# A change to a kernel

A Trainium2 kernel in raw Bass. Each change is traced through the code before it is run; then its result is given, and at the end why.

## The inputs

The reference program's inputs, by name, type and shape:

~~~text
x: float32 [32, 64, 256]
cond_256: float32 [32, 64]
mask_SxS_bk1: bool [64, 64]
L0_cond_Wq: float32 [256, 256]
L0_cond_Wk: float32 [256, 256]
L0_cond_Wv: float32 [256, 256]
L0_cond_Wo: float32 [256, 256]
L0_cond_rms_scale: float32 [256]
L0_cond_Wc: float32 [512, 64]
L0_cond_bc: float32 [512]
L0_ffn_router_w: float32 [8, 256]
L0_ffn_w1: float32 [8, 1024, 256]
L0_ffn_b1: float32 [8, 1024]
L0_ffn_w2: float32 [8, 256, 1024]
L0_ffn_b2: float32 [8, 256]
L1_cond_rms_w: float32 [256]
L1_cond_wg_W: float32 [256, 8]
L1_cond_wg_b: float32 [8]
L1_cond_gg_W: float32 [64, 8]
L1_cond_gg_b: float32 [8]
L1_cond_W1: float32 [8, 256, 512]
L1_cond_b1: float32 [8, 512]
L1_cond_W2: float32 [8, 512, 512]
L1_cond_b2: float32 [8, 512]
L1_cond_W3: float32 [8, 512, 256]
L1_cond_b3: float32 [8, 256]
L1_ffn_norm_w: float32 [256]
L1_ffn_wq: float32 [256, 2048]
L1_ffn_keys: float32 [8, 64, 2, 128]
L1_ffn_expert_down: float32 [4096, 256]
L1_ffn_expert_up: float32 [4096, 256]
~~~

## The kernel

This version passes the check below. Parts that the changes do not touch are left out, as marked.

~~~python
from contextlib import ExitStack
import numpy as np
import concourse.bass as bass
from concourse import mybir
F32 = mybir.dt.float32
BF16 = mybir.dt.bfloat16
U32 = mybir.dt.uint32
I32 = mybir.dt.int32
U8 = mybir.dt.uint8
ALU = mybir.AluOpType
ACT = mybir.ActivationFunctionType
AX = mybir.AxisListType
P = 128
BATCH, SEQ, D = 32, 64, 256
TOK = BATCH * SEQ
NT = TOK // P
KD = D // P
# ... lines 18 to 24 left out
PE_N = PKEYS * PKEYS
# ... lines 26 to 30 left out
NC, G2, SUB = PE_N // P, 2 * P, 16
GROUPS = TOK // G2
SPLIT = 4
PART = PE_N // SPLIT
# ... lines 35 to 50 left out
def memory(nc, root):
# ... lines 52 to 54 left out
    m.banks = root.enter_context(nc.psum_tensor("banks", [P, 8, 512], F32))
# ... lines 56 to 81 left out
    m.rows_in = nc.dram_tensor("rows_in", [TOK, D], F32, kind="Internal").ap()
    m.rows_out = nc.dram_tensor("rows_out", [GT * P, D], F32, kind="Internal").ap()
# ... lines 84 to 102 left out
    m.before = sb("before", [P, NT, NE])
# ... lines 104 to 131 left out
    m.wq, m.wk, m.wv, m.wo = (carve(KD, D) for _ in range(4))
    m.xt = [carve(KD, 512) for _ in range(2)]
    m.qt = [carve(KD, 512) for _ in range(2)]
    m.kt = [carve(KD, 512) for _ in range(2)]
    m.kbd = [carve(KD, 8, SEQ) for _ in range(2)]
# ... lines 137 to 140 left out
    m.vbd = [[carve(8, 2 * DH) for _ in range(2)] for _ in range(3)]
# ... lines 142 to 157 left out
    m.hid = carve(NC, G2)
    m.hidf = m.hid.rearrange("p c t -> p (c t)")
# ... lines 160 to 162 left out
    m.downT = carve(KD, PE_N)
    m.up = carve(NC, D)
    m.wkey = carve(KD, 2 * PH * PKEYS)
    m.xnT = carve(KD, TOK)
    m.iotax = carve(P * SUB // 2).bitcast(BF16).rearrange("p (a t) -> p a t", t=SUB)
    attf = m.att[:, :, :].rearrange("p n d -> p (n d)")
    m.lo, m.hi, m.hw = [], [], []
    for n in range(2):
        o = n * 2048
        m.lo.append(attf[:, o:o + 1024].bitcast(BF16).rearrange("p (a t) -> p a t", t=SUB))
        m.hi.append(attf[:, o + 1024:o + 1280].bitcast(BF16).rearrange("p (a t) -> p a t", t=SUB))
        m.hw.append(attf[:, o + 1280:o + 2048].bitcast(BF16).rearrange("p (m a t) -> p m a t", m=3, t=SUB))
    m.sims, m.rest = [m.ht[0][:, :], m.tokens4[:, :]], m.ht[1][:, :]
# ... lines 176 to 193 left out
    m.prod2 = m.rest.bitcast(BF16).rearrange("p (m n) -> p m n", m=16)
# ... lines 195 to 204 left out
ld_wq ld_wkvo ld_xt0 ld_xt1 ld_mask ld_x ld_small ld_w0 ld_w1 ld_rows ld_bias ld_keys ld_down ld_up
# ... lines 206 to 216 left out
sims_done sims_copied sims_taken packs_ready packs_turned w_copied turn_copied rest_taken kept hot_ready g_done weighed_hid
hid_done gelu_done out0_done out1_done out_added ld_store
# ... lines 219 to 286 left out
    banks, ident = m.banks, m.ident
# ... lines 288 to 374 left out
def attention_dve(e, m, s, own):
    banks = m.banks
# ... lines 377 to 398 left out
    def values(i):
        for bb in range(2):
# ... lines 401 to 407 left out
            for par in range(2):
                half = slice(par * SEQ, (par + 1) * SEQ)
                q = e.tensor_copy(m.vbd[i % 3][bb][half, :, par * DH:(par + 1) * DH],
                                  banks[half, vb, 0:P].rearrange("p (h d) -> p h d", h=8))
# ... lines 412 to 472 left out
    banks = m.banks
# ... lines 474 to 531 left out
    banks = m.banks
# ... lines 533 to 563 left out
    banks = m.banks
# ... lines 565 to 609 left out
    banks, score = m.banks, m.logit
# ... lines 611 to 690 left out
    banks = m.banks
# ... lines 692 to 719 left out
def experts0_pe(e, m, s):
    banks = m.banks
# ... lines 722 to 728 left out
    def outputs(j):
        x = expert_of(e, m, j)
        by = B_Y + j % 2
        e.wait_ge(s["h_gelu"], j + 1)
        if j > 1:
            e.wait_ge(s["ys_ready"], j - 1)
        for c in range(F0 // P):
            q = e.matmul(banks[:, by, 0:D], m.ht[j % 2][:, c * P:(c + 1) * P], m.weights[:, bass.ds(x * REG + 2048 + c * D, D)],
                         start=(c == 0), stop=(c == F0 // P - 1))
        q.then_inc(s["y_done"], 1)
# ... lines 739 to 741 left out
    for j in range(GT):
# ... lines 743 to 747 left out
        for half in range(2):
            for c in range(4 * half, 4 * half + 4):
                for k in range(KD):
                    q = e.matmul(banks[:, B_H + 2 * (j % 2) + half, (c % 4) * P:(c % 4 + 1) * P], w[:, k, c * P:(c + 1) * P],
# ... lines 752 to 757 left out
        else:
            outputs(j - 1)
    outputs(GT - 1)
def experts0_dve(e, m, s, own):
    banks = m.banks
# ... lines 763 to 767 left out
    def outputs(j):
        x = expert_of(e, m, j)
        e.wait_ge(s["y_done"], j + 1)
        if j > 1:
            e.wait_ge(s[f"st_ys{j % 2}"], 16 * (j // 2))
        e.tensor_tensor(m.ys[j % 2][:, :], banks[:, B_Y + j % 2, 0:D], m.ybias_f[:, bass.ds(x * D, D)], ALU.add).then_inc(s["ys_ready"], 1)
    e.wait_ge(s["tiles_ready"], 1)
    inputs(0)
    for j in range(GT):
# ... lines 777 to 782 left out
        if j > 0:
            outputs(j - 1)
    outputs(GT - 1)
def experts0_act(e, m, s):
    banks = m.banks
    for j in range(GT):
# ... lines 789 to 792 left out
        for c in range(8):
            if c % 4 == 0:
                e.wait_ge(s["h_done"], 2 * j + c // 4 + 1)
            q = e.activation(m.ht[n][:, c * P:(c + 1) * P], banks[:, B_H + 2 * n + c // 4, (c % 4) * P:(c % 4 + 1) * P],
                             ACT.Gelu, bias=m.bcol[:, n, c:c + 1])
# ... lines 798 to 863 left out
    banks = m.banks
# ... lines 865 to 907 left out
    banks, score = m.banks, m.logit
# ... lines 909 to 936 left out
def experts1_pe(e, m, s):
    banks = m.banks
# ... lines 939 to 947 left out
    def hidden(j, bank, src, chunks, offset, done):
        w = m.first1[j % FIRST1][:, offset:offset + chunks * M1].rearrange("p (k f) -> p k f", k=chunks)
        for c in range(M1 // P):
            for k in range(chunks):
                q = e.matmul(banks[:, bank, c * P:(c + 1) * P], w[:, k, c * P:(c + 1) * P], src(k),
                             start=(k == 0), stop=(k == chunks - 1))
        q.then_inc(s[done], 1)
# ... lines 955 to 957 left out
    for j in range(GT + 2):
        n, m1, m2 = j % 2, (j - 1) % 2, (j - 2) % 2
        if j < GT:
# ... lines 961 to 964 left out
            hidden(j, A_H1 + n, lambda k: m.xnt[:, n, k, :], KD, 0, "h1_done")
# ... lines 966 to 969 left out
            if j == 2:
                e.wait_ge(s["ld_w1"], 16 * NE)
            e.wait_ge(s["h2_relu"], j - 1)
            if j >= 4:
                e.wait_ge(s["ys1_ready"], j - 3)
            for c in range(M1 // P):
                q = e.matmul(banks[:, A_Y + m2, 0:D], m.ht[m2][:, M1 + c * P:M1 + (c + 1) * P],
                             m.weights[:, bass.ds(x * REG + 3072 + c * D, D)], start=(c == 0), stop=(c == M1 // P - 1))
            q.then_inc(s["y1_done"], 1)
        if 1 <= j <= GT:
            e.wait_ge(s["h1_relu"], j)
            if j > 2:
                e.wait_ge(s["h2_relu"], j - 2)
            hidden(j - 1, A_H2 + m1, lambda k: m.ht[m1][:, k * P:(k + 1) * P], M1 // P, 1024, "h2_done")
def experts1_dve(e, m, s, own):
    banks = m.banks
    def inputs(j):
        e.wait_ge(s["xb_turned"], j + 1)
        if j > 1:
            e.wait_ge(s["h1_done"], j - 1)
        e.tensor_copy(m.xnt[:, j % 2, :, :].rearrange("p c t -> p (c t)"), banks[:, A_X, 0:D]).then_inc(s["xbt_copied"], 1)
    e.wait_ge(s["tiles_ready"], 2)
    inputs(0)
    for j in range(GT + 2):
        n, m1, m2 = j % 2, (j - 1) % 2, (j - 2) % 2
        if j < GT:
            x = expert_of(e, m, j)
            if j > 1:
                e.wait_ge(s["h1_relu"], j - 1)
                e.wait_ge(s["h2_relu"], j - 1)
            e.tensor_copy(m.bcol[:, n, 0:4], m.m1f[:, bass.ds(x * 4, 4)])
            e.tensor_copy(m.bcol[:, n, 4:8], m.m2f[:, bass.ds(x * 4, 4)]).then_inc(s["bcol1_ready"], 1)
            if j + 1 < GT:
                inputs(j + 1)
        if j >= 2:
            x = expert_of(e, m, j - 2)
            e.wait_ge(s["y1_done"], j - 1)
            if j == 2:
                e.wait_ge(s["ld_bias"], 16)
            if j >= 4:
                e.wait_ge(s[f"st_ys{m2}"], 16 * (YS_STORES[m2] + (j - 2) // 2))
            e.tensor_tensor(m.ys[m2][:, :], banks[:, A_Y + m2, 0:D], m.ybias_f[:, bass.ds(x * D, D)], ALU.add
                            ).then_inc(s["ys1_ready"], 1)
        if 1 <= j <= GT:
            e.wait_ge(s["h2_done"], j)
            e.wait_ge(s["bcol1_ready"], j)
            if j > 2:
                e.wait_ge(s["y1_done"], j - 2)
            for c in range(4):
                q = e.tensor_scalar(m.ht[m1][:, M1 + c * P:M1 + (c + 1) * P], banks[:, A_H2 + m1, c * P:(c + 1) * P],
                                    m.bcol[:, m1, 4 + c:5 + c], 0.0, ALU.add, ALU.max)
            q.then_inc(s["h2_relu"], 1)
def experts1_act(e, m, s):
    banks = m.banks
    for j in range(GT):
        n = j % 2
        e.wait_ge(s["h1_done"], j + 1)
        e.wait_ge(s["bcol1_ready"], j + 1)
        if j > 1:
            e.wait_ge(s["h2_done"], j - 1)
        for c in range(4):
            q = e.activation(m.ht[n][:, c * P:(c + 1) * P], banks[:, A_H1 + n, c * P:(c + 1) * P], ACT.Relu, bias=m.bcol[:, n, c:c + 1])
        q.then_inc(s["h1_relu"], 1)
def load_first1(e, m, s, io, j):
    x, w = expert_of(e, m, j), m.first1[j % FIRST1]
    e.dma_start(w[:, 0:1024].rearrange("p (c f) -> p c f", c=KD),
                io["W1"][bass.ds(x, 1), :, :].rearrange("o (c p) f -> p (o c) f", p=P)).then_inc(s[f"ld_second{j % FIRST1}"], 16)
    e.dma_start(w[:, 1024:3072].rearrange("p (c f) -> p c f", c=M1 // P),
                io["W2"][bass.ds(x, 1), :, :].rearrange("o (c p) f -> p (o c) f", p=P)).then_inc(s[f"ld_second{j % FIRST1}"], 16)
def experts1_sp(e, m, s, io):
    e.wait_ge(s["tiles_ready"], 2)
    for j in range(FIRST1):
        load_first1(e, m, s, io, j)
    for j in range(GT):
        if FIRST1 <= j + FIRST1 - 1 < GT and j > 0:
            e.wait_ge(s["h2_done"], j)
            load_first1(e, m, s, io, j + FIRST1 - 1)
        if j == 2 * NT - 1:
            e.wait_ge(s["y1_done"], 2 * NT)
            e.dma_start(m.wqp, io["wqp"]).then_inc(s["ld_keys"], 16)
# ... lines 1050 to 1059 stand in the diff
    e.wait_ge(s["ld_keys"], 32)
    e.wait_ge(s["xbt_copied"], GT)
    e.wait_ge(s["h1_relu"], GT)
    e.wait_ge(s["h2_relu"], GT)
    for c in range(KD):
        for half in range(2):
            for g in range(8):
                q = e.matmul(banks[:, 2 * c + half, g * PKEYS:(g + 1) * PKEYS], m.wqp[:, half * 8 + g, c * P:(c + 1) * P],
                             m.keyp[:, half * 8 + g, :], start=True, stop=True)
            q.then_inc(s["wkey_done"], 1)
    e.wait_ge(s["ys1_ready"], GT)
    for i in range(NT):
        if i == 4:
            for half in range(4):
                similar_pe(e, m, s, half // 2, half % 2)
        e.wait_ge(s["scaled_n"], i + 1)
        if i > 1:
            e.wait_ge(s["xn_ready"], i - 1)
        for c in range(KD):
            q = e.transpose(banks[:, 4 + i % 2, c * P:(c + 1) * P], m.att[:, i, c * P:(c + 1) * P], m.ident[:, :])
        q.then_inc(s["n_turned"], 1)
def norms_act(e, m, s):
    for c in range(KD):
        for half in range(2):
            e.wait_ge(s["wkey_done"], 2 * c + half + 1)
            e.copy(m.wkey[:, c, half * 512:(half + 1) * 512], m.banks[:, 2 * c + half, :]).then_inc(s["wkey_copied"], 1)
    for n in range(2):
        e.wait_ge(s[f"st_ys{n}"], 2 * 16 * YS_STORES[n])
    def group(q):
        root_act(e, s, m.rms[:, 4 * q:4 * q + 4], 3 + q)
        for i in range(4 * q, 4 * q + 4):
            e.wait_ge(s["n_turned"], i + 1)
            for c in range(KD):
                x = e.activation(m.xnT[:, c, i * P:(i + 1) * P], m.banks[:, 4 + i % 2, c * P:(c + 1) * P],
                                 ACT.Copy, scale=m.normw[:, c:c + 1])
            x.then_inc(s["xn_ready"], 1)
    for i in range(NT):
        e.wait_ge(s["mixed"], NT + i + 1)
        if i > 1:
            e.wait_ge(s["squared"], 2 * NT + i - 1)
        e.activation(m.ys[i % 2][:, :], m.att[:, i, :], ACT.Square, accum_out=m.ssq[:, i:i + 1]).then_inc(s["squared"], 1)
        if i % 4 == 0 and i:
            group(i // 4 - 1)
            if i == 4:
                for half in range(4):
                    similar_act(e, m, s, half // 2, half % 2)
    group(NT // 4 - 1)
def norms_dve(e, m, s, own, selection):
    e.tensor_copy(m.gate[:, :, :], m.top8[:, :, 0:TOPK])
    def edges():
        e.wait_ge(s["y1_done"], GT)
        for k in range(16):
            e.memset(m.ta[:, k, :], float(FIRST[k]))
            e.memset(m.tm[:, k, :], float(k))
            e.memset(m.td[:, k, :], float(FIRST[k] - FIRST[k - 1]) if k else 0.0).then_inc(*own.up())
        e.wait_ge(own.sem, own.n)
    def group(q):
        e.wait_ge(s["squared"], 2 * NT + 4 * q + 4)
        scale_sums_dve(e, s, m.rms[:, 4 * q:4 * q + 4], m.ssq[:, 4 * q:4 * q + 4], 1e-5, own)
        invert_dve(e, s, m.rms[:, 4 * q:4 * q + 4], 3 + q, own)
        for i in range(4 * q, 4 * q + 4):
            e.tensor_scalar(m.att[:, i, :], m.att[:, i, :], m.rms[:, i:i + 1], None, ALU.mult).then_inc(s["scaled_n"], 1)
    edges()
    for i in range(NT):
        mix_landed(e, s, i, 0, 1)
        e.tensor_scalar(m.att[:, i, :], m.mixb2[(2 * i) % 8], m.gate[:, i, 0:1], None, ALU.mult).then_inc(*own.up())
        e.wait_ge(own.sem, own.n)
        mix_landed(e, s, i, 1, 1)
        e.scalar_tensor_tensor(m.att[:, i, :], m.mixb2[(2 * i + 1) % 8], m.gate[:, i, 1:2], m.att[:, i, :], ALU.mult, ALU.add
                               ).then_inc(s["mixed"], 1)
# ... lines 1130 to 1136 stand in the diff
        e.wait_ge(s["mixed"], NT + i + 1)
        o = c % SPLIT * PART
        if c < SPLIT:
            e.dma_start(m.downT[:, :, o:o + PART], io["downT"][:, o:o + PART].rearrange("(k p) n -> p k n", p=P)
                        ).then_inc(s["ld_down"], 16)
        else:
            e.dma_start(m.up[:, o // P:(o + PART) // P, :], io["up"][o:o + PART, :].rearrange("(c p) n -> p c n", p=P)
                        ).then_inc(s["ld_up"], 16)
def iotax_pool(e, m, s):
    e.wait_ge(s["y1_done"], GT)
    e.iota(m.iotax, [[1, P], [0, SUB]], base=0, channel_multiplier=0, allow_small_or_imprecise_dtypes=True).then_inc(s["iotax_ready"], 1)
def similar_pe(e, m, s, i, half):
    k = 2 * i + half
    if k == 0:
        e.wait_ge(s["wkey_copied"], 4)
    else:
        e.wait_ge(s["sims_copied"], k)
    e.wait_ge(s["xn_ready"], i + 1)
    for c in range(KD):
        q = e.matmul(m.banks[:, B_SIM, :], m.xnT[:, c, i * P:(i + 1) * P], m.wkey[:, c, half * 512:(half + 1) * 512],
                     start=(c == 0), stop=(c == KD - 1))
    q.then_inc(s["sims_done"], 1)
def similar_act(e, m, s, i, half):
    e.wait_ge(s["sims_done"], 2 * i + half + 1)
    if i > 1:
        e.wait_ge(s["sims_taken"], i - 1)
    e.copy(m.sims[i % 2][:, half * 512:(half + 1) * 512], m.banks[:, B_SIM, :]).then_inc(s["sims_copied"], 1)
def select_dve(e, m, s, own, i):
    def top16(vals, idxs, src, spare):
        n = src.shape[1]
        first, marked, second = [], [], []
        for g in range(n):
            e.max(vals(g)[:, 0:8], src[:, g, :]).then_inc(*own.up())
            first.append(own.n)
            yield
        for g in range(n):
            e.wait_ge(own.sem, first[g])
            e.max_index(idxs(g)[:, 0:8], vals(g)[:, 0:8], src[:, g, :])
            yield
        for g in range(n):
            e.match_replace(spare[:, g, :], vals(g)[:, 0:8], src[:, g, :], -3e38).then_inc(*own.up())
            marked.append(own.n)
            yield
        for g in range(n):
            e.wait_ge(own.sem, marked[g])
            e.max(vals(g)[:, 8:16], spare[:, g, :]).then_inc(*own.up())
            second.append(own.n)
            yield
        for g in range(n):
            e.wait_ge(own.sem, second[g])
            q = e.max_index(idxs(g)[:, 8:16], vals(g)[:, 8:16], spare[:, g, :])
            if g < n - 1:
                yield
        q.then_inc(*own.up())
        yield
        return own.n
    e.wait_ge(s["sims_copied"], 2 * i + 2)
    picked = yield from top16(lambda g: m.top[:, g * 16:(g + 1) * 16], lambda g: m.topi[:, g * 16:(g + 1) * 16],
                              m.sims[i % 2].rearrange("p (g k) -> p g k", k=PKEYS), m.rest.rearrange("p (g k) -> p g k", k=PKEYS))
    e.wait_ge(own.sem, picked)
    tp = m.top.rearrange("p (h s r) -> p h s r", h=PH, s=2)
    for a0, na, nb in BLOCKS:
        sh = [P, PH, na, nb]
        q = e.tensor_tensor(m.cand[:, :, FIRST[a0]:FIRST[a0 + na]].rearrange("p h (a b) -> p h a b", a=na),
                            bcast(tp[:, :, 0, a0:a0 + na], "p h (a o) -> p h a o", sh, o=1),
                            bcast(tp[:, :, 1, 0:nb], "p h (o b) -> p h o b", sh, o=1), ALU.add)
    q.then_inc(*own.up())
    paired = own.n
    e.tensor_copy(m.key_f, m.topi).then_inc(s["sims_taken"], 1)
    e.wait_ge(s["sims_taken"], i + 1)
    kf = m.key_f.rearrange("p (h s m) -> p s m h", h=PH, s=2)
    for half in range(2):
        e.tensor_copy(m.di[:, half, 0, :], kf[:, half, 0, :])
        q = e.tensor_tensor(m.di[:, half, 1:16, :], kf[:, half, 1:16, :], kf[:, half, 0:15, :], ALU.subtract)
    q.then_inc(*own.up())
    e.wait_ge(own.sem, paired)
    picked = yield from top16(lambda h: m.w16[:, h * 16:(h + 1) * 16], lambda h: m.j16[:, h * 16:(h + 1) * 16], m.cand, m.cand2)
    e.wait_ge(own.sem, picked)
    turned = lambda a: a.rearrange("p (h r) -> p r h", h=PH)
    e.tensor_copy(m.jh.rearrange("p (r h) -> p r h", h=PH), turned(m.j16)).then_inc(*own.up())
    placed = own.n
    if i > 0:
        e.wait_ge(s["packs_turned"], i)
    e.tensor_scalar(m.packs[:, 0:P].rearrange("p (r h) -> p r h", h=PH), turned(m.w16), 0.0, None, ALU.max)
    by_rank = lambda a: a.rearrange("p m (r h) -> p m r h", h=PH)
    every_rank = lambda a: bcast(a, "p m (o h) -> p m o h", [P, 16, 16, PH], o=1)
    def compare(position, edge):
        e.tensor_tensor(by_rank(m.cmp), bcast(position, "p (o r h) -> p o r h", [P, 16, 16, PH], o=1, h=PH),
                        every_rank(edge), ALU.is_ge).then_inc(*own.up())
    def products(dst, steps):
        e.tensor_tensor(by_rank(dst), by_rank(m.cmp), every_rank(steps), ALU.mult).then_inc(*own.up())
        return own.n
    def halve(src, dst, w, ready):
        e.wait_ge(own.sem, ready)
        if w > 1:
            e.tensor_tensor(dst[:, 0:w, :], src[:, 0:2 * w:2, :], src[:, 1:2 * w:2, :], ALU.add).then_inc(*own.up())
        else:
            e.tensor_tensor(dst, src[:, 0, :], src[:, 1, :], ALU.add).then_inc(*own.up())
        return own.n
    yield
    e.wait_ge(own.sem, placed)
    compare(m.jh, m.ta)
    yield
    e.wait_ge(own.sem, own.n)
    b, k = products(m.prod, m.td), products(m.prod2, m.di[:, 0, :, :])
    yield
    b, k = halve(m.prod, m.sum8, 8, b), halve(m.prod2, m.cmp, 8, k)
    yield
    b, k = halve(m.sum8, m.prod, 4, b), halve(m.cmp, m.prod2, 4, k)
    yield
    b, k = halve(m.prod, m.sum8, 2, b), halve(m.prod2, m.cmp, 2, k)
    yield
    b, k = halve(m.sum8, m.bh, 1, b), halve(m.cmp, m.i1h, 1, k)
    yield
    e.wait_ge(own.sem, b)
    e.tensor_tensor(m.bh, m.jh, m.bh, ALU.subtract).then_inc(*own.up())
    column = own.n
    e.wait_ge(own.sem, k)
    e.tensor_scalar(m.q_h, m.i1h, float(PKEYS // 2), None, ALU.is_ge).then_inc(*own.up())
    upper = own.n
    yield
    e.wait_ge(own.sem, column)
    compare(m.bh, m.tm)
    compared = own.n
    e.wait_ge(own.sem, upper)
    e.scalar_tensor_tensor(m.packs[:, P:2 * P], m.q_h, -float(PKEYS // 2), m.i1h, ALU.mult, ALU.add)
    yield "chain"
    e.wait_ge(own.sem, compared)
    b = products(m.prod, m.di[:, 1, :, :])
    yield "chain"
    for src, dst, w in ((m.prod, m.sum8, 8), (m.sum8, m.prod, 4), (m.prod, m.sum8, 2), (m.sum8, m.i2h, 1)):
        b = halve(src, dst, w, b)
        yield "chain"
    e.wait_ge(own.sem, b)
    e.scalar_tensor_tensor(m.packs[:, 2 * P:3 * P], m.q_h, float(PKEYS), m.i2h, ALU.mult, ALU.add).then_inc(s["packs_ready"], 1)
def rest_parts_dve(e, m, s, own, i):
    wpart = m.wpart[i % 2]
    e.wait_ge(s["turn_copied"], i + 1)
    e.tensor_tensor(m.wres[:, 0, :], m.banks[:, B_TR, 0:P], wpart[:, 0, :], ALU.subtract).then_inc(s["rest_taken"], 1)
    yield
    e.wait_ge(s["rest_taken"], i + 1)
    e.tensor_copy(wpart[:, 1, :], m.wres[:, 0, :]).then_inc(*own.up())
    made = own.n
    yield
    e.wait_ge(own.sem, made)
    e.tensor_tensor(m.wres[:, 1, :], m.wres[:, 0, :], wpart[:, 1, :], ALU.subtract).then_inc(*own.up())
    made = own.n
    yield
    e.wait_ge(own.sem, made)
    e.tensor_copy(wpart[:, 2, :], m.wres[:, 1, :]).then_inc(s["kept"], 1)
def advance(work, n):
    for _ in range(n):
# ... lines 1289 to 1316 stand in the diff
        if i > 0:
            e.wait_ge(s["rest_taken"], i)
        for k in range(3):
            x = e.transpose(banks[:, B_TR, k * P:(k + 1) * P], m.packs[:, k * P:(k + 1) * P], m.ident[:, :])
        x.then_inc(s["packs_turned"], 1)
    def spread(i, k):
        n, step = k % 2, NS * i + k
        e.wait_ge(s["hot_ready"], step + 1)
        if step > 1:
            e.wait_ge(s["weighed_hid"], step - 1)
        for t in range(SUB):
            for part in range(3):
# ... lines 1329 to 1385 stand in the diff
        cols = slice(k * SUB, (k + 1) * SUB)
        one = lambda a, w: bcast(a, "p (o t) -> p o t", [P, w, SUB], o=1)
        e.wait_ge(s["kept"], i + 1)
        if step == 0:
            e.wait_ge(s["iotax_ready"], 1)
            e.wait_ge(s["n_turned"], NT)
        elif step > 1:
            e.wait_ge(s["g_done"], step - 1)
        e.tensor_tensor(m.hi[n], m.iotax[:, 0:NC, :], one(m.turn[i % 2][:, 0, cols], NC), ALU.is_equal).then_inc(*own.up())
        e.tensor_tensor(m.lo[n], m.iotax, one(m.turn[i % 2][:, 1, cols], P), ALU.is_equal)
        e.wait_ge(own.sem, own.n)
        e.tensor_tensor(m.hw[n], bcast(m.hi[n], "p (o a) t -> p o a t", [P, 3, NC, SUB], o=1),
                        bcast(m.wpart[i % 2][:, :, cols], "p m (o t) -> p m o t", [P, 3, NC, SUB], o=1), ALU.mult
                        ).then_inc(s["hot_ready"], 1)
# ... lines 1400 to 1441 stand in the diff
        e.wait_ge(s["out_added"], i + 1)
        e.dma_start(out[i * P:(i + 1) * P, :], m.x_sb[:, i, :]).then_inc(s["ld_store"], 16)
    e.wait_ge(s["ld_store"], 16 * NT)
def build(nc, io, out):
    with ExitStack() as root:
        m, s = memory(nc, root), semaphores(nc, root)
        dve, act, pool = Own(s["dve_own"]), Own(s["act_own"]), Own(s["pool_own"])
        smalls = loads_sp(nc.sync, m, s, io)
        def pool_program(e):
            constants_pool(e, m, s, pool)
            experts0_pool(e, m, s)
            mix_pool(e, m, s, m.mixb, 0)
            experts1_pool(e, m, s)
            mix_pool(e, m, s, m.mixb2, 1)
            iotax_pool(e, m, s)
        def sp_program(e):
            attention_sp(e, m, s, io)
            store_rows_sp(e, m, s, m.att, "att_modulated", 0)
            e.wait_ge(s["logits_done"], NT)
            for x in range(NE - NA, NE):
                load_last0(e, m, s, io, x)
            experts0_sp(e, m, s, io)
            mix0_sp(e, m, s, io)
            experts1_sp(e, m, s, io)
            norms_sp(e, m, s, io)
            keyed_sp(e, m, s, out)
        def pe_program(e):
            attention_pe(e, m, s)
            modulation_pe(e, m, s, smalls)
            route_pe(e, m, s, 0)
            experts0_pe(e, m, s)
            gating_pe(e, m, s)
            route_pe(e, m, s, 1)
            experts1_pe(e, m, s)
            norms_pe(e, m, s)
            keyed_pe(e, m, s)
        def dve_program(e):
            attention_dve(e, m, s, dve)
            modulation_dve(e, m, s, dve)
            route_dve(e, m, s, 0, dve)
            gates0_dve(e, m, s, dve)
            experts0_dve(e, m, s, dve)
            mix0_dve(e, m, s, dve)
# ... lines 1485 to 1493 stand in the diff
            gates0_act(e, m, s)
            experts0_act(e, m, s)
            gating_act(e, m, s)
            experts1_act(e, m, s)
            norms_act(e, m, s)
            keyed_act(e, m, s)
        pool_program(nc.gpsimd)
        sp_program(nc.sync)
        pe_program(nc.tensor)
        dve_program(nc.vector)
        act_program(nc.scalar)
def layout(i):
    A = {k: np.asarray(v) for k, v in i.items()}
    x = A["x"].reshape(TOK, D)
    def cols(b):
        return b.reshape(NE, -1, P).transpose(2, 0, 1)
    order = np.arange(PE_N).reshape(2, PKEYS // 2, PKEYS).transpose(1, 0, 2).reshape(-1)
    wv = A["L0_cond_Wv"].T.reshape(D, HEADS // 2, 2, DH)
    d = dict(
        x=x, xT=x.T, mask=A["mask_SxS_bk1"].view(np.uint32), condT=A["cond_256"].T,
        wqT=A["L0_cond_Wq"].T, wkT=A["L0_cond_Wk"].T, woT=A["L0_cond_Wo"].T,
        wvT=wv.transpose(0, 2, 1, 3).reshape(D, D),
        rms_scale=A["L0_cond_rms_scale"].reshape(1, D), wcT=A["L0_cond_Wc"].T, bc=A["L0_cond_bc"].reshape(1, 2 * D),
        routerT=A["L0_ffn_router_w"].T, w1T=A["L0_ffn_w1"].transpose(0, 2, 1), b1=cols(A["L0_ffn_b1"]),
        w2T=A["L0_ffn_w2"].transpose(0, 2, 1), b2=A["L0_ffn_b2"],
        rms_w=A["L1_cond_rms_w"].reshape(KD, P).T, wg_W=A["L1_cond_wg_W"], wg_b=A["L1_cond_wg_b"].reshape(1, NE),
        gg_W=A["L1_cond_gg_W"], gg_b=A["L1_cond_gg_b"].reshape(1, NE),
        W1=A["L1_cond_W1"], m1=cols(A["L1_cond_b1"]), W2=A["L1_cond_W2"], m2=cols(A["L1_cond_b2"]),
        W3=A["L1_cond_W3"], m3=A["L1_cond_b3"], norm_w=A["L1_ffn_norm_w"].reshape(KD, P).T,
        wqp=A["L1_ffn_wq"].reshape(D, 2 * PH, PDK).transpose(2, 1, 0),
        keysT=A["L1_ffn_keys"].transpose(3, 0, 2, 1).reshape(PDK, 2 * PH, PKEYS),
        downT=A["L1_ffn_expert_down"][order].T, up=A["L1_ffn_expert_up"][order],
    )
    return {k: np.ascontiguousarray(v) for k, v in d.items()}
def kernel(**inputs):
    from concourse import bacc
    from concourse.bass_utils import run_bass_kernel_spmd
    arrays = layout(inputs)
    nc = bacc.Bacc("TRN2", target_bir_lowering=False, num_devices=1)
    io = {n: nc.dram_tensor(f"in_{n}", a.shape, mybir.dt.from_np(a.dtype), kind="ExternalInput").ap()
          for n, a in arrays.items()}
    out = nc.dram_tensor("out_0", [TOK, D], F32, kind="ExternalOutput").ap()
    build(nc, io, out)
    r = run_bass_kernel_spmd(nc, [{f"in_{n}": a for n, a in arrays.items()}], core_ids=[0])
    return r.results[0]["out_0"].reshape(BATCH, SEQ, D)
~~~

## The check

Each version is built for the chip and then run in the instruction-level simulator with its race detector on. The run must end, and the outputs must be finite and agree with the reference within bounds. A version can fail by a data race, a semaphore race, a deadlock, NaN or inf, wrong values, a read of memory that it has not written, or a refusal by the build. The simulator fills memory that was never written with NaN and refuses most reads of bytes that still belong to an earlier tile. The race detector takes semaphore waits and drains, with what follows from them, as order. Queue order serves between TensorE's matmuls and transposes, except in the row-tile case below; on another engine it does not order a compute instruction's write after an earlier compute instruction's read, whatever the distance. It also counts as data races, when nothing orders them, two engines on one PSUM bank and 32-partition quadrant, reads included; two matmuls from different row tiles of one tiling mode into one bank and quadrant; and two Pool instructions in which different Q7 cores both read or both write the same 16 partitions, the cores being counted from each operand's start partition. A wait on an engine's compute instruction covers its earlier compute instructions. Most reads of SBUF or PSUM bytes last written under another tensor's name are refused, padding included.

## Change 1, to the kernel above

~~~diff
--- before.py
+++ after.py
@@ -1050,10 +1050,12 @@
             e.dma_start(m.keyp, io["keysT"]).then_inc(s["ld_keys"], 16)
         store_ys_sp(e, m, s, j, "ys1_ready")
 B_SIM, B_HID, B_G, B_OUT, B_TR = 0, 1, 3, 5, 7
-NQ, NS = NC // 2, P // SUB
-TURN_FIRST = [4] + [13] * (GROUPS - 1)
-SIMILAR_AT = (12, 13, 14, 15)
-TURN_SECOND = 2
+NQ, NS = 8, P // SUB
+CQ = NC // NQ
+SIMILAR_AT = (2, 3)
+TURN_AT = 5
+NEXT_QUOTA = (24, 24, 6, 6, 200)
+LATER_QUOTA = (0, 0, 0, 0, 0, 24, 24, 24)
 WEIGHTS_AT = (3, 5, 7, 8, 9, 10, 11, 12)
 def norms_pe(e, m, s):
     banks = m.banks
@@ -1130,7 +1132,7 @@
         if i % 4 == 0 and i:
             group(i // 4 - 1)
         if i > 4:
-            advance(selection, 32)
+            advance(selection, 10)
     group(NT // 4 - 1)
 def norms_sp(e, m, s, io):
     for c, i in enumerate(WEIGHTS_AT):
@@ -1289,28 +1291,30 @@
         next(work, None)
 def keyed_pe(e, m, s):
     banks = m.banks
-    def outputs(g, n, q):
+    def outputs(i, q):
         if q == 0:
-            e.wait_ge(s["ld_up"], 16 * SPLIT)
-            e.wait_ge(s["weighed_hid"], NS * (2 * g + n + 1))
-            if g > 0:
-                e.wait_ge(s["out_added"], 2 * (g - 1) + n + 1)
-        for c in (2 * q, 2 * q + 1):
-            x = e.matmul(banks[:, B_OUT + n, 0:D], m.hid[:, c, n * P:(n + 1) * P], m.up[:, c, :],
+            e.wait_ge(s["weighed_hid"], NS * (i + 1))
+            if i == 0:
+                e.wait_ge(s["ld_up"], 16 * SPLIT)
+            if i > 1:
+                e.wait_ge(s["out_added"], i - 1)
+        for c in range(CQ * q, CQ * (q + 1)):
+            x = e.matmul(banks[:, B_OUT + i % 2, 0:D], m.hid[:, c, i % 2 * P:(i % 2 + 1) * P], m.up[:, c, :],
                          start=(c == 0), stop=(c == NC - 1))
-        x.then_inc(s[f"out{n}_done"], 1)
-    def hidden(g, q):
-        k, b = NQ * g + q, B_HID + q % 2
+        x.then_inc(s[f"out{i % 2}_done"], 1)
+    def hidden(i, q):
+        k = NQ * i + q
+        b = B_HID + k % 2
         if k == 0:
             e.wait_ge(s["ld_down"], 16 * SPLIT)
             e.wait_ge(s["wkey_copied"], 4)
             e.wait_ge(s["xn_ready"], NT)
         if k > 1:
             e.wait_ge(s["gelu_done"], k - 1)
-        for h in range(2):
+        for h in range(CQ):
             for c in range(KD):
-                x = e.matmul(banks[:, b, h * G2:(h + 1) * G2], m.downT[:, c, (2 * q + h) * P:(2 * q + h + 1) * P],
-                             m.xnT[:, c, g * G2:(g + 1) * G2], start=(c == 0), stop=(c == KD - 1))
+                x = e.matmul(banks[:, b, h * P:(h + 1) * P], m.downT[:, c, (CQ * q + h) * P:(CQ * q + h + 1) * P],
+                             m.xnT[:, c, i * P:(i + 1) * P], start=(c == 0), stop=(c == KD - 1))
         x.then_inc(s["hid_done"], 1)
     def turn_over(i):
         e.wait_ge(s["packs_ready"], i + 1)
@@ -1329,57 +1333,50 @@
                 x = e.matmul(banks[:, B_G + n, t * NC:(t + 1) * NC], m.lo[n][:, :, t], m.hw[n][:, part, :, t],
                              start=(part == 0), stop=(part == 2))
         x.then_inc(s["g_done"], 1)
-    for g in range(GROUPS):
-        i0, i1 = 2 * g, 2 * g + 1
-        hidden(g, 0)
-        hidden(g, 1)
-        for q in range(NQ):
-            if g > 0:
-                for n in range(2):
-                    outputs(g - 1, n, q)
-            if 0 < q < NQ - 1:
-                hidden(g, q + 1)
-            if q == TURN_FIRST[g]:
-                turn_over(i0)
-            if q in SIMILAR_AT and g + 1 < GROUPS:
-                half = SIMILAR_AT.index(q)
-                similar_pe(e, m, s, i0 + 2 + half // 2, half % 2)
-        for step in range(2 * NS):
-            spread(i0 + step // NS, step % NS)
-            if step == TURN_SECOND:
-                turn_over(i1)
-    for n in range(2):
-        for q in range(NQ):
-            outputs(GROUPS - 1, n, q)
+    for q in range(NQ):
+        hidden(0, q)
+    turn_over(0)
+    for i in range(NT):
+        for k in range(NS):
+            spread(i, k)
+            if i > 0:
+                outputs(i - 1, k)
+            if i + 1 < NT:
+                hidden(i + 1, k)
+                if k == TURN_AT:
+                    turn_over(i + 1)
+            if i + 2 < NT and k in SIMILAR_AT:
+                similar_pe(e, m, s, i + 2, SIMILAR_AT.index(k))
+    for q in range(NQ):
+        outputs(NT - 1, q)
 def keyed_act(e, m, s):
     banks = m.banks
-    def gelu(g, q):
-        k = NQ * g + q
+    def gelu(i, q):
+        k, slot = NQ * i + q, slice(i % 2 * P, (i % 2 + 1) * P)
         e.wait_ge(s["hid_done"], k + 1)
-        if g > 0:
-            for n in range(2):
-                e.wait_ge(s[f"out{n}_done"], NQ * (g - 1) + q + 1)
-        elif q == 0:
+        if i > 1:
+            e.wait_ge(s[f"out{i % 2}_done"], NQ * (i // 2 - 1) + q + 1)
+        elif k == 0:
             e.wait_ge(s["mixed"], 2 * NT)
-        e.activation(m.hid[:, 2 * q:2 * q + 2, :].rearrange("p c t -> p (c t)"), banks[:, B_HID + q % 2, :], ACT.Gelu
-                     ).then_inc(s["gelu_done"], 1)
+        e.activation(m.hid[:, CQ * q:CQ * (q + 1), slot], banks[:, B_HID + k % 2, :].rearrange("p (c t) -> p c t", c=CQ),
+                     ACT.Gelu).then_inc(s["gelu_done"], 1)
     def turn_over(i):
         e.wait_ge(s["packs_turned"], i + 1)
         if i > 1:
-            e.wait_ge(s["weighed_hid"], NS * (i // 2 * 2))
+            e.wait_ge(s["weighed_hid"], NS * (i - 1))
         e.copy(m.wpart[i % 2][:, 0, :], banks[:, B_TR, 0:P])
         e.copy(m.turn[i % 2].rearrange("p a n -> p (a n)"), banks[:, B_TR, P:3 * P]).then_inc(s["turn_copied"], 1)
-    for g in range(GROUPS):
-        i0 = 2 * g
-        for q in range(NQ):
-            gelu(g, q)
-            if q == TURN_FIRST[g]:
-                turn_over(i0)
-            if q in SIMILAR_AT and g + 1 < GROUPS:
-                half = SIMILAR_AT.index(q)
-                similar_act(e, m, s, i0 + 2 + half // 2, half % 2)
-        turn_over(i0 + 1)
-def keyed_dve(e, m, s, own, selection):
+    for q in range(NQ):
+        gelu(0, q)
+    turn_over(0)
+    for i in range(NT - 1):
+        for k in range(NS):
+            gelu(i + 1, k)
+            if k == TURN_AT:
+                turn_over(i + 1)
+            if i + 2 < NT and k in SIMILAR_AT:
+                similar_act(e, m, s, i + 2, SIMILAR_AT.index(k))
+def keyed_dve(e, m, s, own, selections):
     banks = m.banks
     def spread(i, k):
         n, step = k % 2, NS * i + k
@@ -1400,42 +1397,36 @@
     def weigh(i, k):
         t0 = (i % 2) * P + k * SUB
         e.wait_ge(s["g_done"], NS * i + k + 1)
-        e.wait_ge(s["gelu_done"], NQ * (i // 2 + 1))
+        e.wait_ge(s["gelu_done"], NQ * (i + 1))
         e.tensor_tensor(m.hid[:, :, t0:t0 + SUB], m.hid[:, :, t0:t0 + SUB],
                         banks[:, B_G + k % 2, :].rearrange("p (t c) -> p c t", c=NC), ALU.mult).then_inc(s["weighed_hid"], 1)
     def add_out(i):
         e.wait_ge(s[f"out{i % 2}_done"], NQ * (i // 2 + 1))
         e.tensor_tensor(m.x_sb[:, i, :], m.x_sb[:, i, :], banks[:, B_OUT + i % 2, 0:D], ALU.add).then_inc(s["out_added"], 1)
-    def beginning(i):
-        yield from rest_parts_dve(e, m, s, own, i)
-        yield
-        spread(i, 0)
-        yield
-        spread(i, 1)
-    for g in range(GROUPS):
-        i0, i1 = 2 * g, 2 * g + 1
-        second, begun = select_dve(e, m, s, own, i1), beginning(i0)
-        for kind in selection:
-            if kind == "chain":
-                advance(second, 16)
-        for kind in second:
-            if kind == "chain":
-                next(begun, None)
-        advance(begun, 6)
-        rest = rest_parts_dve(e, m, s, own, i1)
-        if g + 1 < GROUPS:
-            selection = select_dve(e, m, s, own, i0 + 2)
-        for step in range(2 * NS):
-            weigh(i0 + step // NS, step % NS)
-            if step + 2 < 2 * NS:
-                spread(i0 + (step + 2) // NS, (step + 2) % NS)
-            if step < 2 and g > 0:
-                add_out(i0 - 2 + step)
-            if TURN_SECOND < step < TURN_SECOND + 3:
-                advance(rest, 2)
-            if step > TURN_SECOND + 2 and g + 1 < GROUPS:
-                advance(selection, 2)
-    add_out(NT - 2)
+    for kind in selections[0]:
+        if kind == "chain":
+            advance(selections[1], 6)
+    rest = rest_parts_dve(e, m, s, own, 0)
+    for _ in rest:
+        advance(selections[1], 6)
+    for k in range(2):
+        spread(0, k)
+    for i in range(NT):
+        if i + 1 < NT:
+            rest = rest_parts_dve(e, m, s, own, i + 1)
+        for k in range(NS):
+            weigh(i, k)
+            if k == 0 and i > 0:
+                add_out(i - 1)
+            if k + 2 < NS:
+                spread(i, k + 2)
+            elif i + 1 < NT:
+                advance(rest, 9)
+                spread(i + 1, k + 2 - NS)
+            if k < len(NEXT_QUOTA) and i + 1 < NT:
+                advance(selections[i + 1], NEXT_QUOTA[k])
+            if i + 2 < NT:
+                advance(selections[i + 2], LATER_QUOTA[k])
     add_out(NT - 1)
 def keyed_sp(e, m, s, out):
     for i in range(NT):
@@ -1485,9 +1476,9 @@
             gating_dve(e, m, s, dve)
             route_dve(e, m, s, 1, dve)
             experts1_dve(e, m, s, dve)
-            selection = select_dve(e, m, s, dve, 0)
-            norms_dve(e, m, s, dve, selection)
-            keyed_dve(e, m, s, dve, selection)
+            selections = [select_dve(e, m, s, dve, i) for i in range(NT)]
+            norms_dve(e, m, s, dve, selections[0])
+            keyed_dve(e, m, s, dve, selections)
         def act_program(e):
             attention_act(e, m, s, act)
             modulation_act(e, m, s, act)
~~~

### Trace

1. The hunks in order.
 - Constants: `NQ` becomes 8, `CQ = NC // NQ`; `SIMILAR_AT`, `TURN_AT`, `NEXT_QUOTA` and `LATER_QUOTA` replace the turn constants.
 - `norms_dve`: `advance(selection, 10)` replaces 32.
 - `keyed_pe` helpers: `outputs(i, q)` and `hidden(i, q)` work per tile of 128 tokens. They touch banks 5/6 and 1/2, `m.hid`, `weighed_hid`, `out_added`, `out{n}_done`, `hid_done`.
 - `keyed_pe` loop: spread, outputs of the previous tile, hidden of the next, turn-over and similarities share one k loop.
 - `keyed_act`: same restructure, with new thresholds on `out{n}_done` and `weighed_hid`.
 - `keyed_dve`: `weigh` waits on `gelu_done` per tile; new loop with `add_out(i - 1)` at k == 0 and quotas for two selections.
 - `dve_program`: builds a list of 16 selection generators.

2. Sizes. `half * 512` spans `8 * PKEYS`, so PKEYS = 64, PE_N = 4096, NC = 32, NS = 128 // 16 = 8, NT = 16, CQ = 4. `hidden` writes h*128 for h = 0..3, or 512 fp32: exactly one bank. Each h group closes (c = 0, 1) before the next group's start flag clears the bank's bits, so no open sum is lost. The four column ranges are disjoint.

3. The GELU operand. Output `m.hid[:, CQ * q:CQ * (q + 1), slot]` is [128, 4, 128], and the input is the bank viewed as [128, 4, 128]. ScalarE may read PSUM and write SBUF, and partitions stay in dim 0. Legal. The eight calls cover chunks 0..31, as `outputs` reads them.

4. Is slot reuse in `m.hid` ordered? `gelu(2, q)` waits `out0_done >= 8*(1-1)+q+1 = q+1`, so `outputs(0, q)` has read chunks 4q..4q+3. For i = 15, q = 7 the threshold is 8*6+8 = 56, the end of tile 13. `outputs(i, 0)` waited `weighed_hid >= 8*(i+1)`, so the weigh accesses are behind it too. Ordered.

5. Banks 1/2: `hidden` step k waits `gelu_done >= k-1`, which covers step k-2 in the same bank. With NQ even, parity continues across tiles: k = 7 uses bank 2, k = 8 bank 1. Banks 5/6: `outputs(i, 0)` for i > 1 waits `out_added >= i-1`, so `add_out(i-2)` has left the bank. Both close.

6. Selections share `m.rest`, `m.cand` and `m.di`. Do two run at once harmfully? The first `top16` has 16 groups and 80 yields, the second 8 groups and 40; the 121st `next` meets `packs_turned`. In the prologue selection 1 advances 6 times for each of 6 chain yields, then 6 for each of 3 rest yields: 54 steps. It stays in the first `top16`, touching `m.top`, `m.topi` and `m.rest`. Selection 0 last reads `m.prod2` (on `m.rest`) before its own wait on `k`, ahead of the first chain yield. Selection 0's reads of `m.top` and `m.topi` lie behind the waits on `paired` and `sims_taken`. Closes.

7. In tile 0, selection 1 reaches 78, 102, 108, 114, then ends at k = 4 through the quota of 200. Its `packs_turned >= 1` comes from `turn_over(0)` in the PE prologue. Selection 2 begins at k = 5, after selection 1 ended. It needs `sims_copied >= 6`, which comes from (0, k = 2, 3) on PE and ACT, both before their `turn_over(1)`. No cycle here.

8. Transposes in bank 7: PE `turn_over(1)` waits `packs_ready >= 2` (given by DVE in (0, 4)) and `rest_taken >= 1` (given in the prologue). ACT copies and gives `turn_copied` 2. DVE takes the rest at (0, 6), after `weigh(0, 6)`. PE `spread(0, 6)` follows `turn_over(1)`, whose inputs are already met. ACT's `weighed_hid >= NS*(i-1)` for i = 2 is 8, i.e. tile 0 weighed; this also protects `wpart[0]` and `turn[0]` from being overwritten while tile 0's spreads read them. Closes.

9. Tile 0 end on DVE. After `weigh(0, 6)` comes `spread(1, 0)`, after `weigh(0, 7)` comes `spread(1, 1)`. Every `spread` on DVE increments `hot_ready` once. Tile 0 gave 8, so `hot_ready` stands at 10 and `weighed_hid` at 8.

10. Tile 1, k = 0 on DVE. `weigh(1, 0)` waits `g_done >= 9` and `gelu_done >= 16`; PE's `spread(1, 0)` and the tile 1 GELUs, issued in ACT's i = 0 pass, supply these. The next line is `if k == 0 and i > 0: add_out(i - 1)`. `add_out(0)` starts with `e.wait_ge(s[f"out{i % 2}_done"], NQ * (i // 2 + 1))`, so it waits `out0_done >= 8`. Only after it in DVE order stands `spread(i, k + 2)`, i.e. `spread(1, 2)`.

11. Question: can PE raise `out0_done` to 8 without `spread(1, 2)` from DVE? PE in tile 1:
 - k = 0: `spread(1, 0)` needs `hot_ready >= 9`, met; `outputs(0, 0)` needs `weighed_hid >= 8`, met; `out0_done` = 1; `hidden(2, 0)`.
 - k = 1: `spread(1, 1)` needs `hot_ready >= 10`, met, and `weighed_hid >= 8`, met; `outputs(0, 1)` makes `out0_done` = 2; `hidden(2, 1)`.
 - k = 2: `spread(1, 2)` has step = 10 and runs `e.wait_ge(s["hot_ready"], step + 1)`, so 11. `hot_ready` is 10.
 `outputs(0, 2)` through `outputs(0, 7)` stand behind that wait in PE's program, each giving one of the six missing increments.

12. Does anything else break the circle? `out{n}_done` is incremented only at the end of `outputs`, once per q. `hot_ready` is incremented only in the DVE `spread`. ACT supplies neither; it runs `gelu(2, 0)` and `gelu(2, 1)`, then waits for `out0_done >= 3` or `hid_done >= 19`. An engine's program waits at its own `wait_ge` before issuing what follows. So DVE waits on PE's outputs 2..7, and PE waits on DVE's `spread(1, 2)`: a cycle with no timing in it. In the version before, `outputs(g - 1, n, q)` for all q came before the group's spreads, so the same early `add_out` wait was satisfiable. With outputs distributed over k that property is gone.

13. Remaining places. The last `add_out(NT - 1)` has outputs with no spreads between them, so it alone would end. In `norms_dve`, 11 advances of 10 leave selection 0 at 110 steps, and the loop in `keyed_dve` finishes it. Some declarations of semaphores and buffers are left out; none is needed for the cycle.

14. Weighing: steps 2 to 8 leave no race or illegal operand ahead of tile 1. The cycle of steps 10 to 12 is met on every schedule, early in tile 1, with `hot_ready` at 10 against 11 and `out0_done` at 2 against 8. The forecast is a deadlock.

Verdict before the run: it deadlocks (chance of passing: 2 in 100).

### Result

The version deadlocked.

~~~text
DeadlockException: Deadlock detected!
simulate(): machine quiescent with 5 timeline(s) still parked — deadlock:
  Core 0: DVE waits for PE, PE waits for DVE.
  Core 0: DVE is stuck at I-23633 (TensorTensor, kernel.py:1405): out0_done (Sem221) is 2 and must be >= 8. PE I-10866 (Matmult, kernel.py:1302) would add 1, but comes 52 instructions after I-10814, where PE is stuck; 61 more instructions would add to it.
  Core 0: PE is stuck at I-10814 (EventSemaphore, just before kernel.py:1333): hot_ready (Sem216) is 10 and must be >= 11. DVE I-23639 (TensorTensor, kernel.py:1394) would add 1, but comes 4 instructions after I-23633, where DVE is stuck; 117 more instructions would add to it.
  Core 0: SP is stuck at I-2232 (DMACopy, kernel.py:1434): out_added (Sem223) is 0 and must be >= 1. DVE I-23633 (TensorTensor, kernel.py:1405) would add 1, but DVE is stuck at it; 15 more instructions would add to it.
  Core 0: ACT is stuck at I-29808 (EventSemaphore, just before kernel.py:1361): hid_done (Sem219) is 18 and must be >= 19. PE I-10875 (Matmult, kernel.py:1316) would add 1, but comes 60 instructions after I-10814, where PE is stuck; 109 more instructions would add to it.
~~~

## Trying a fix

Steps 10 to 12 found this: `add_out(0)` needs `out0_done` 8 but sees 2, before DVE can raise `hot_ready` from 10 to PE's 11; SP and ACT follow. `add_out(i - 1)` must follow all `hot_ready` increments for tile `i`; after `weigh(i, NS - 1)`, no wait precedes the last output.

~~~diff
--- before.py
+++ after.py
@@ -1417,5 +1417,5 @@
         for k in range(NS):
             weigh(i, k)
-            if k == 0 and i > 0:
+            if k == NS - 1 and i > 0:
                 add_out(i - 1)
             if k + 2 < NS:
~~~

`weigh(i, 7)` has already waited for PE's `spread(i, 7)`, and `outputs(i - 1, 7)` follows it without another wait, so `out{n}_done` reaches its count. The later addition still precedes `outputs(i + 1, 0)`, which needs `out_added >= i`. No semaphore count or buffer size changes. The remaining risk is a fault beyond tile 1 that the deadlock hid, in selection hand-over or the alternating slots of `m.hid`; the printed waits appear to close both, so a pass is likely. Chance of passing: 88 in 100.

The patched version passed the check.

The patched version passes, so the run confirms that the cycle is gone and that nothing it hid stops the later tiles; it was not run on a chip. The patch cures the fault and keeps the restructured loops. It gives up the early addition: `add_out(i - 1)` now stands at the end of tile `i`, ahead of `spread(i + 1, 1)`, so that spread also waits for `outputs(i - 1, 7)`. No other printed place needs mending.

## Why change 1 failed

A wait for a whole batch may stand only where every increment that it counts can come without work that follows it in the waiting engine's own program. The rule comes from the code: each engine's program meets its waits in order, `out{n}_done` is raised only by PE's `outputs`, and `hot_ready` only by DVE's `spread`. Before the change, PE issued all outputs of a group ahead of the next group's spreads, which protected the early addition. A chip would hang too (not run): the Trainium skill ("Debugging Trainium Hangs") names an unsatisfiable set of semaphore waits as a usual cause of hangs.

The trace in hindsight. The forecast was right, and steps 10 to 12 decided it. Step 12 is borne out for ACT as well, with `hid_done` at 18 against 19. Steps 2 and 6 take PKEYS and the group counts from printed slices, since their definitions are left out; step 13 leaves hidden declarations open. The result confirms that tile 0 completes, as steps 7 to 9 said. The clean findings on `m.hid`, the banks and the selections are backed, beyond the point of the deadlock early in tile 1, only by the patched version's pass.

To carry over. When one engine's batch of matmuls is spread over the steps of a later loop, check every wait for the whole batch. If it stands ahead of work that those later steps need, count both semaphores at that point in both programs.
